# Earlier first max pass: split load of the first key group, column-major max chunks, and half of the first layernorm moved to ScalarE

A Trainium2 kernel in raw Bass, reviewed for correctness before it was run.

## The reference

~~~python
import numpy as np
import jax
import jax.numpy as jnp
def _softmax(x, axis=-1):
    return jax.nn.softmax(x, axis=axis)
def _gelu(x):
    return jax.nn.gelu(x, approximate=True)
def _silu(x):
    return jax.nn.silu(x)
def _sigmoid(x):
    return jax.nn.sigmoid(x)
def _layernorm(x, axis=-1, eps=1e-05):
    m = jnp.mean(x, axis=axis, keepdims=True)
    v = jnp.var(x, axis=axis, keepdims=True)
    return (x - m) / jnp.sqrt(v + eps)
def _scatter_add(tgt, idx, src, axis=0):
    return tgt.at[idx].add(src)
def _segment_sum(src, seg, n):
    return jax.ops.segment_sum(src, seg, n)
kernel_name = 'mk_flamingo_gated_d1_seqx_r4_2399ab'
def setup_inputs(seed: int=0):
    np.random.seed(seed)
    _w = jnp.asarray
    def _rec_inputs():
        import jax
        import jax.numpy as jnp
        _rk = jax.random.key(seed)
        x = 7.22e-05 + 1 * jax.random.normal(jax.random.fold_in(_rk, 1), (1, 2048, 256), jnp.float32)
        _lenS = 2048 - jax.random.randint(jax.random.fold_in(_rk, 7), (1,), 0, max(1, 2048 // 4) + 1, jnp.int32)
        _lenS2 = 1601 - jax.random.randint(jax.random.fold_in(_rk, 8), (1,), 0, max(1, 1601 // 4) + 1, jnp.int32)
        _ctx_768P = jax.random.normal(jax.random.fold_in(_rk, 11), (1, 16, 192), jnp.float32)
        _ctx_768c = jax.random.dirichlet(jax.random.fold_in(_rk, 511), 0.3 * jnp.ones((16,), jnp.float32), (1, 1601))
        _ctx_768t = jnp.einsum('bsk,bkd->bsd', _ctx_768c, _ctx_768P)
        _ctx_768t = _ctx_768t * jax.lax.rsqrt(jnp.mean(jnp.square(_ctx_768t)) + 1e-12) * 0.953939
        ctx_768 = 2.09791e-05 + 1.00001 * (_ctx_768t + 0.3 * jax.random.normal(jax.random.fold_in(_rk, 611), (1, 1601, 192), jnp.float32))
        _g = jax.random.normal(jax.random.fold_in(_rk, 9001), (2, 1), jnp.float32)
        _g = jnp.sign(_g) * jnp.maximum(jnp.abs(_g), 1.0) + (_g == 0) * 1.0
        g_xattn = _g[0]
        g_ffn = _g[1]
        return (x, ctx_768, g_xattn, g_ffn)
    x, ctx_768, g_xattn, g_ffn = _rec_inputs()
    def _L0_xattn_setup():
        import jax, jax.numpy as jnp
        import numpy as np
        IN_DIM = 256
        CTX_DIM = 192
        NUM_HEADS = 16
        HEAD_DIM = IN_DIM // NUM_HEADS
        SCALE = 1.0 / float(np.sqrt(HEAD_DIM))
        key = jax.random.key(seed)
        ks = jax.random.split(key, 10)
        B, NQ, NKV = (8, 256, 128)
        s_in = 1.0 / float(np.sqrt(IN_DIM))
        s_ctx = 1.0 / float(np.sqrt(CTX_DIM))
        return {'x': jax.random.normal(ks[0], (B, NQ, IN_DIM), dtype=jnp.float32), 'context': jax.random.normal(ks[1], (B, NKV, CTX_DIM), dtype=jnp.float32), 'Wq': jax.random.normal(ks[2], (IN_DIM, IN_DIM), dtype=jnp.float32) * s_in, 'bq': jax.random.normal(ks[3], (IN_DIM,), dtype=jnp.float32) * 0.01, 'Wk': jax.random.normal(ks[4], (IN_DIM, CTX_DIM), dtype=jnp.float32) * s_ctx, 'bk': jax.random.normal(ks[5], (IN_DIM,), dtype=jnp.float32) * 0.01, 'Wv': jax.random.normal(ks[6], (IN_DIM, CTX_DIM), dtype=jnp.float32) * s_ctx, 'bv': jax.random.normal(ks[7], (IN_DIM,), dtype=jnp.float32) * 0.01, 'Wo': jax.random.normal(ks[8], (IN_DIM, IN_DIM), dtype=jnp.float32) * s_in, 'bo': jax.random.normal(ks[9], (IN_DIM,), dtype=jnp.float32) * 0.01}
    _L0_xattn_all = _L0_xattn_setup()
    _L0_xattn_in = {k: v for k, v in _L0_xattn_all.items() if k in ('Wq', 'bq', 'Wk', 'bk', 'Wv', 'bv', 'Wo', 'bo')}
    del _L0_xattn_all
    def _L0_ffn_setup():
        import jax, jax.numpy as jnp
        import numpy as np
        QMAX = 127.0
        def _ste_round(v):
            return v + jax.lax.stop_gradient(jnp.round(v) - v)
        def _act_fake_quant(x, clip_factor):
            scale = jax.nn.sigmoid(clip_factor) * jnp.max(jnp.abs(x)) / QMAX
            return jnp.clip(_ste_round(x / scale), -QMAX - 1.0, QMAX) * scale
        def _weight_fake_quant(w):
            scale = jnp.max(jnp.abs(w), axis=1, keepdims=True) / QMAX
            return jnp.clip(_ste_round(w / scale), -QMAX - 1.0, QMAX) * scale
        key = jax.random.key(seed)
        k1, k2, k3, k4 = jax.random.split(key, 4)
        B, S, H, I = (8, 2048, 256, 704)
        return {'x': jax.random.normal(k1, (B, S, H), dtype=jnp.float32), 'clip_x': jnp.full((1,), 4.0, dtype=jnp.float32), 'clip_down': jnp.full((1,), 4.0, dtype=jnp.float32), 'w_gate': jax.random.normal(k2, (I, H), dtype=jnp.float32) * 0.02, 'w_up': jax.random.normal(k3, (I, H), dtype=jnp.float32) * 0.02, 'w_down': jax.random.normal(k4, (H, I), dtype=jnp.float32) * 0.02}
    _L0_ffn_all = _L0_ffn_setup()
    _L0_ffn_in = {k: v for k, v in _L0_ffn_all.items() if k in ('clip_x', 'clip_down', 'w_gate', 'w_up', 'w_down')}
    del _L0_ffn_all
    return {'x': x, 'ctx_768': ctx_768, 'g_xattn': g_xattn, 'g_ffn': g_ffn, 'L0_xattn_Wq': _L0_xattn_in['Wq'], 'L0_xattn_bq': _L0_xattn_in['bq'], 'L0_xattn_Wk': _L0_xattn_in['Wk'], 'L0_xattn_bk': _L0_xattn_in['bk'], 'L0_xattn_Wv': _L0_xattn_in['Wv'], 'L0_xattn_bv': _L0_xattn_in['bv'], 'L0_xattn_Wo': _L0_xattn_in['Wo'], 'L0_xattn_bo': _L0_xattn_in['bo'], 'L0_ffn_clip_x': _L0_ffn_in['clip_x'], 'L0_ffn_clip_down': _L0_ffn_in['clip_down'], 'L0_ffn_w_gate': _L0_ffn_in['w_gate'], 'L0_ffn_w_up': _L0_ffn_in['w_up'], 'L0_ffn_w_down': _L0_ffn_in['w_down']}
def reference(x, ctx_768, g_xattn, g_ffn, L0_xattn_Wq, L0_xattn_bq, L0_xattn_Wk, L0_xattn_bk, L0_xattn_Wv, L0_xattn_bv, L0_xattn_Wo, L0_xattn_bo, L0_ffn_clip_x, L0_ffn_clip_down, L0_ffn_w_gate, L0_ffn_w_up, L0_ffn_w_down):
    import jax
    import jax.numpy as jnp
    def _L0_xattn_ref(x, context, Wq, bq, Wk, bk, Wv, bv, Wo, bo):
        import jax, jax.numpy as jnp
        import numpy as np
        IN_DIM = 256
        CTX_DIM = 192
        NUM_HEADS = 16
        HEAD_DIM = IN_DIM // NUM_HEADS
        SCALE = 1.0 / float(np.sqrt(HEAD_DIM))
        q = x @ Wq.T + bq
        k = context @ Wk.T + bk
        v = context @ Wv.T + bv
        B, NQ, _ = q.shape
        NKV = k.shape[1]
        q = q.reshape(B, NQ, NUM_HEADS, HEAD_DIM)
        k = k.reshape(B, NKV, NUM_HEADS, HEAD_DIM)
        v = v.reshape(B, NKV, NUM_HEADS, HEAD_DIM)
        attn = jnp.einsum('bihd,bjhd->bhij', q, k) * SCALE
        attn = jax.nn.softmax(attn, axis=-1)
        out = jnp.einsum('bhij,bjhd->bihd', attn, v)
        out = out.reshape(B, NQ, IN_DIM)
        return out @ Wo.T + bo
    def _L0_ffn_ref(x, clip_x, clip_down, w_gate, w_up, w_down):
        import jax, jax.numpy as jnp
        import numpy as np
        QMAX = 127.0
        def _ste_round(v):
            return v + jax.lax.stop_gradient(jnp.round(v) - v)
        def _act_fake_quant(x, clip_factor):
            scale = jax.nn.sigmoid(clip_factor) * jnp.max(jnp.abs(x)) / QMAX
            return jnp.clip(_ste_round(x / scale), -QMAX - 1.0, QMAX) * scale
        def _weight_fake_quant(w):
            scale = jnp.max(jnp.abs(w), axis=1, keepdims=True) / QMAX
            return jnp.clip(_ste_round(w / scale), -QMAX - 1.0, QMAX) * scale
        xq = _act_fake_quant(x, clip_x[0])
        gate = jnp.einsum('bsh,ih->bsi', xq, _weight_fake_quant(w_gate))
        up = jnp.einsum('bsh,ih->bsi', xq, _weight_fake_quant(w_up))
        h = _act_fake_quant(jax.nn.silu(gate) * up, clip_down[0])
        return jnp.einsum('bsi,hi->bsh', h, _weight_fake_quant(w_down))
    x = x + jnp.tanh(g_xattn[0]) * _L0_xattn_ref(_layernorm(x, axis=-1), ctx_768, L0_xattn_Wq, L0_xattn_bq, L0_xattn_Wk, L0_xattn_bk, L0_xattn_Wv, L0_xattn_bv, L0_xattn_Wo, L0_xattn_bo)
    x = x + jnp.tanh(g_ffn[0]) * _L0_ffn_ref(_layernorm(x, axis=-1), L0_ffn_clip_x, L0_ffn_clip_down, L0_ffn_w_gate, L0_ffn_w_up, L0_ffn_w_down)
    return x
_drawn_inputs = setup_inputs
def setup_inputs(seed=0):
    import zlib
    import numpy as np
    out = dict(_drawn_inputs(seed))
    spreads = {}
    factors = {'L0_xattn_bq': 43.75, 'L0_xattn_bk': 64.0, 'L0_xattn_bv': 8.0, 'L0_xattn_bo': 7.62}
    for name, (base, spread) in spreads.items():
        noise = np.random.default_rng([zlib.crc32(name.encode()), seed]).standard_normal(out[name].shape)
        drawn = base * np.exp(spread * noise) if base else spread * noise
        out[name] = jnp.asarray(drawn.astype(out[name].dtype))
    for name, factor in factors.items():
        out[name] = (out[name] * factor).astype(out[name].dtype)
    return out
~~~

## The kernel before

This version passed the check below.

Parts that the change does not touch are left out, as marked.

~~~python
from contextlib import ExitStack
import numpy as np
import concourse.bass as bass
from concourse import mybir
F32 = mybir.dt.float32
BF16 = mybir.dt.bfloat16
ALU = mybir.AluOpType
ACT = mybir.ActivationFunctionType
AX = mybir.AxisListType
I32 = mybir.dt.int32
RMAX = bass.bass_isa.ReduceOp.max
P = 128
NQ, D = 2048, 256
NK, DC = 1601, 192
HEADS, HD = 16, 16
SCALE = 1.0 / float(np.sqrt(HD))
FF = 704
EPS = 1e-5
QMAX = 127.0
MAGIC = 1.5 * 2.0 ** 23
TOK = NQ // P
QB = 512
NB = NQ // QB
GH = 4
NG = HEADS // GH
KT = -(-NK // P)
KLAST = NK - (KT - 1) * P
TERMS = 6
SHIFT = TERMS * HD
QROWS = SHIFT + 3
K_PART = [2, 1, 0, 1, 0, 0]
Q_RUNS = [3, 2, 1]
PSLOTS = 4
ROOT_GUESS = 1597463007.0
WARM, WARM_LOAD, WARM_X, WARM_H = 14, 54, 44, 48
LAG = 2
PRING = 4
HALVES = D // P
CC = DC // 2
KCH = [(0, 401), (401, 400), (801, 400), (1201, 400)]
IT = -(-FF // P)
ILAST = FF - (IT - 1) * P
QT = QB // P
TILES = GH * QT
MAIN = NK // 512
TAIL0 = MAIN * 512
CHUNKS = [([i], r) for i in range(TILES) for r in range(MAIN)]
CHUNKS += [(list(range(a, b)), MAIN) for a, b in ((0, 6), (6, 11), (11, TILES))]
NCH = len(CHUNKS)
EARLY = 24
SOON = 7
MXR, SCR = 4, 3
def chunk_plan():
    plan = []
    for s in range(KT):
        who, s, n, total, first = (1, s, SOON, NCH - EARLY, EARLY) if s < SOON else (2, s - SOON, KT - SOON, EARLY, 0)
        plan.append([(who, first + c) for c in range(total * s // n, total * (s + 1) // n)])
    return plan
PLAN = chunk_plan()
def extra_plan():
    plan = {}
    for t in range(12):
# ... lines 63 to 68 left out
EXTRA = extra_plan()
EXTRAS = [e for at in sorted(EXTRA) for e in EXTRA[at]]
LASTP = EXTRAS.index(("p", 0))
# ... lines 72 to 79 left out
def build(nc, x, ctxT, WqT, WkT, WvT, WoP, bq, bk, bv, bo, wg, wu, wd, g_x, g_f, clip_x, clip_d, out):
    with ExitStack() as ctx:
        sb = lambda name, shape, dt=F32: ctx.enter_context(nc.sbuf_tensor(name, shape, dt))
        sem = lambda name: ctx.enter_context(nc.semaphore(name))
        x_sb = sb("x_sb", [P, TOK, D])
        KSf = sb("KSf", [P, HEADS * NK // 2])
        KS = KSf[:, :].bitcast(BF16).rearrange("p (h n) -> p h n", h=HEADS)
        QS = sb("QS", [P, NG, GH, QB], BF16)
        V = sb("V", [P, KT, HEADS, 2 * HD])
        probs = sb("probs", [P, PRING, GH, QB])
        big = sb("big", [P, 4 * NQ])
        OT = big[:, 0:2 * NQ].rearrange("p (a n) -> p a n", a=2)
# ... lines 92 to 98 left out
        bk_sb = sb("bk_sb", [P, HALVES])
        mx = sb("mx", [P, 2, TILES, MAIN + 1])
        hmx = sb("hmx", [P, 32])
        nm = sb("nm", [P, 32])
        nmT = sb("nmT", [P, 32])
        nmr = sb("nmr", [P, 32])
        nparts = sb("nparts", [P, 3, 32], BF16)
        U = sb("U", [P, 2, QB])
        UT = sb("UT", [P, QB])
        rs = sb("rs", [P, QB // 32])
        R = sb("R", [P, QB])
        stats = sb("stats", [P, TOK, 6])
        mv = sb("mv", [P, TOK, 2])
        std = sb("std", [P, TOK])
        root = sb("root", [P, 3, TOK])
        far = sb("far", [P, 3, TOK])
        rstd = sb("rstd", [P, TOK])
        eps_sb = sb("eps_sb", [P, 1])
        magic = sb("magic", [P, 1])
        unmagic = sb("unmagic", [P, 1])
        scal = sb("scal", [P, 24])
        w_f = xn[:, 0:IT, :]
        wint = xn[:].rearrange("p t d -> p (t d)")[:, IT * D:IT * D + 3 * IT * D // 2].bitcast(BF16).rearrange(
            "p (w i d) -> p w i d", w=3, i=IT)
        wsc = sb("wsc", [P, 3, IT])
        winv = sb("winv", [P, 3, IT])
        PS = ctx.enter_context(nc.psum_tensor("PS", [P, 8, 512], F32))
        pw = probs[:].rearrange("p a b n -> p (a b n)")
        pf = pw[:, 0:2048].rearrange("p (s n) -> p s n", s=PSLOTS)
        pres = pw[:, 2048:4096].rearrange("p (s n) -> p s n", s=PSLOTS)
        parts = pw[:, 4096:7168].bitcast(BF16).rearrange("p (s k n) -> p s k n", s=PSLOTS, k=3)
        wq_sb = pw[:, 7168:7680].rearrange("p (a m) -> p a m", a=HALVES)
        wka, wkb = pw[0:CC, 7680:7936], pw[0:CC, 7936:8192]
        ctxa, ctxb = big[0:CC, 4096:4096 + NK], big[0:CC + 1, 5700:5700 + NK]
        wva, wvb = big[0:CC, 7302:7558], big[0:CC + 1, 7558:7814]
        ctxx = V[:].rearrange("p a b c -> p (a b c)")
# ... lines 135 to 142 left out
        wdT = qs[:, 2 * HALVES * FF:2 * HALVES * FF + IT * D].rearrange("p (i d) -> p i d", i=IT)
        qsf = qs[:, 2 * HALVES * FF + IT * D:3 * GH * QB].bitcast(F32)
        hq = big[:, 0:IT * NQ // 2].bitcast(BF16).rearrange("p (i n) -> p i n", i=IT)
        upb = ctxx[:, 4 * QB:8 * QB].rearrange("p (r n) -> p r n", r=4)
        silu = ctxx[:, 0:4 * QB].rearrange("p (r n) -> p r n", r=4)
        diag = qsf[:, 0:D].rearrange("p (a n) -> p a n", a=2)
        ones = qsf[:, D:D + P]
        wrow = qsf[:, D + P:2 * D + P]
        (TGX, TGF, CX, CD, AMAX, AALL, SX, INVX, HMAX, HALL, SH, INVH, SIGX, SIGD, EX, ED, DUMMY) = range(17)
        col = lambda c: scal[:, c:c + 1]
        q_scr = nc.dram_tensor("q_scr", [HEADS, 3, HD, NQ], BF16, kind="Internal").ap()
        k_scr = nc.dram_tensor("k_scr", [3, HEADS, HD, NK], BF16, kind="Internal").ap()
        m_scr = nc.dram_tensor("m_scr", [3, GH * QB], BF16, kind="Internal").ap()
        x_in = [sem(f"x_in{i}") for i in range(4)]
        ctx_in, wk_in, wq_in, bq_in, wv_in = (sem("ctx_in"), sem("wk_in"), sem("wq_in"), sem("bq_in"), sem("wv_in"))
        wo_in, small_in = (sem("wo_in"), sem("small_in"))
        consts = sem("consts")
        stat_ch, st2, far_ch, u_ch, nm_ch = (sem("stat_ch"), sem("st2"), sem("far_ch"), sem("u_ch"), sem("nm_ch"))
        var_ready, std_ready, rstd_ready, xn_ready = (sem("var_ready"), sem("std_ready"), sem("rstd_ready"), sem("xn_ready"))
        mm_done, evac = (sem("mm_done"), sem("evac"))
        parts_out = [sem(f"parts_out{i}") for i in range(PSLOTS)]
        res_done, mid_cast, parts_done = (sem("res_done"), sem("mid_cast"), sem("parts_done"))
        k_in = [sem(f"k_in{i}") for i in range(NG)]
        q_in = [sem(f"q_in{i}") for i in range(NG)]
        ones_in = sem("ones_in")
        mx_scores, mx_reduced, nparts_ready, m_out, shift_in = (sem("mx_scores"), sem("mx_reduced"), sem("nparts_ready"), sem("m_out"), sem("shift_in"))
        scores, exp_done, probs_free = (sem("scores"), sem("exp_done"), sem("probs_free"))
        u_ready, r_ready, u_free, odd_moved, odd_free = (sem("u_ready"), sem("r_ready"), sem("u_free"), sem("odd_moved"), sem("odd_free"))
        tanh_ready, sig_ready, bias_ch, bias_done = (sem("tanh_ready"), sem("sig_ready"), sem("bias_ch"), sem("bias_done"))
        wload, wmax, wq_ch, wint_ready, diag_ready = (sem("wload"), sem("wmax"), sem("wq_ch"), sem("wint_ready"), sem("diag_ready"))
        extra_mm, extra_done = (sem("extra_mm"), sem("extra_done"))
        o_mm, x2_ready, var2, std2, xn2_ready = (sem("o_mm"), sem("x2_ready"), sem("var2"), sem("std2"), sem("xn2_ready"))
        scales_ready = sem("scales_ready")
        amax_ready, amax_all, sc_ready, f_u, f_xq = (sem("amax_ready"), sem("amax_all"), sem("sc_ready"), sem("f_u"), sem("f_xq"))
        tr_mm, turned_act, turned_dve = (sem("tr_mm"), sem("turned_act"), sem("turned_dve"))
        gu_mm, silu_ready, up_ready, h_pool, h_ready = (sem("gu_mm"), sem("silu_ready"), sem("up_ready"), sem("h_pool"), sem("h_ready"))
        table_in = sem("table_in")
        hmax_ready, hmax_all, sch_ready, hu_ready, hp_ready = (sem("hmax_ready"), sem("hmax_all"), sem("sch_ready"), sem("hu_ready"), sem("hp_ready"))
        hl_ready, hq_ready = (sem("hl_ready"), sem("hq_ready"))
        d_mm, y_tmp, y_ready, y_last, stored = (sem("d_mm"), sem("y_tmp"), sem("y_ready"), sem("y_last"), sem("stored"))
        START = [("k", 0, 0), ("t", 0, 0), ("t", 1, 0), ("k", 0, 1), ("q", 0, 0), ("k", 0, 2), ("k", 0, 3)]
        FIRST = len(START)
        LATER = [("q", 1, 0)] + [("k", 1, c) for c in range(4)]
        for n in range(1, NB):
            LATER += [("t", 0, n), ("t", 1, n), ("q", 0, n), ("q", 1, n)]
        VALUES = [("v", kt, 0) for kt in range(KT)]
        START += LATER + VALUES
        SB = 4
        HOST = 5
        at = {e: i for i, e in enumerate(START)}
        PARTED = [e for e in START if e[0] in "kq"]
# ... lines 194 to 196 left out
        LENT, LOWERED = 3, 2
        OWN = 2
        POOLED = [k for k in range(NB * IT - 2) if k % 3 != 2]
# ... lines 200 to 214 left out
        def _(sp):
            for n in range(4):
                if n == 1:
                    sp.dma_start(ctxa[:, :], ctxT[0:CC, :]).then_inc(ctx_in, 16)
                    sp.dma_start(ctxb[0:CC, :], ctxT[CC:DC, :]).then_inc(ctx_in, 16)
                    sp.dma_start(wq_sb[:, :, :], WqT.rearrange("(a p) m -> p a m", p=P)).then_inc(wq_in, 16)
                sp.dma_start(x_sb[:, 4 * n:4 * n + 4, :], x[512 * n:512 * n + 512, :].rearrange("(t p) d -> p t d", p=P)).then_inc(x_in[n], 16)
            sp.dma_start(wva[:, :], WvT[0:CC, :]).then_inc(wv_in, 16)
            sp.dma_start(wvb[0:CC, :], WvT[CC:DC, :]).then_inc(wv_in, 16)
# ... lines 224 to 228 left out
            sp.wait_ge(consts, 5)
            sp.dma_start(KS[SHIFT:QROWS, 1:HEADS, :], KS[SHIFT:QROWS, 0:1, :].to_broadcast([3, HEADS - 1, NK])).then_inc(ones_in, 16)
            def parts_to_dram(i, ps=range(3)):
                kind, m, c = PARTED[i]
                w = width(PARTED[i])
                if kind == "k":
                    if 2 in ps:
                        sp.wait_ge(parts_done, i + 1)
                        dst = k_scr.rearrange("s h d n -> (h d) s n")[P * m:P * m + P, :, KCH[c][0]:KCH[c][0] + w]
                        sp.dma_start(dst, parts[:, i % PSLOTS, :, 0:w]).then_inc(parts_out[i % PSLOTS], 16)
                    return
                for p in ps:
                    sp.wait_ge((evac, mid_cast, parts_done)[p], (at[PARTED[i]] if p == 0 else i) + 1)
                    sp.dma_start(q_scr[8 * m:8 * m + 8, p, :, QB * c:QB * c + w], parts[:, i % PSLOTS, p, 0:w]).then_inc(parts_out[i % PSLOTS], 16)
            def all_in_dram(n, first=0):
                for r in range(PSLOTS):
                    last = max([i for i in range(first, n) if i % PSLOTS == r], default=None)
                    if last is not None:
                        sp.wait_ge(parts_out[r], stored_by(r, last + 1))
            def load_k(g):
                for t in range(TERMS):
                    sp.dma_start(KS[HD * t:HD * t + HD, GH * g:GH * g + GH, :],
                                 k_scr[K_PART[t], GH * g:GH * g + GH].rearrange("h d n -> d h n")).then_inc(k_in[g], 16)
            def load_q(b, g):
                r0 = 0
                for n in Q_RUNS:
                    sp.dma_start(QS[r0:r0 + HD * n, g, :, :],
                                 q_scr[GH * g:GH * g + GH, 0:n, :, bass.ds(b * QB, QB)].rearrange("h s d n -> (s d) h n")).then_inc(q_in[g], 16)
                    r0 += HD * n
            def shift(b, g):
                n = group(b, g)
                sp.wait_ge(nparts_ready, n + 1)
                for a in range(4):
                    sp.dma_start(m_scr.rearrange("s (c a r) -> a c s r", c=16, a=4)[a], nparts[32 * a:32 * a + 16, :, :]).then_inc(m_out, 16)
                sp.wait_ge(m_out, 64 * n + 64)
                sp.dma_start(QS[SHIFT:SHIFT + 3, g, :, :], m_scr.rearrange("s (h n) -> s h n", h=GH)).then_inc(shift_in, 16)
                sp.wait_ge(shift_in, 16 * n + 16)
            q0 = part_at[("q", 0, 0)]
            for i in range(HOST):
                parts_to_dram(i)
            all_in_dram(q0 + 1, q0)
            load_q(0, 0)
            all_in_dram(HOST)
            load_k(0)
            load_q(0, 1)
            load_k(1)
            for i in range(HOST, len(PARTED)):
                parts_to_dram(i)
            shift(0, 0)
            all_in_dram(len(PARTED))
            for g in (2, 3):
                load_q(0, g)
                load_k(g)
            def body(b, last):
                for g in range(NG):
                    if not (last and g == NG - 1):
                        shift(b + (g + 1) // NG, (g + 1) % NG)
                    if not last:
                        sp.wait_ge(scores, 52 * group(b, g) + 52)
                        load_q(b + 1, g)
                    if g % 2 and not (last and g == NG - 1):
                        sp.wait_ge(u_free, group(b, g) + 3)
                        for j in range(GH):
                            sp.dma_start(OT[32 * j + HD:32 * j + 2 * HD, g // 2, bass.ds(b * QB, QB)],
                                         OdT[32 * j:32 * j + HD, g // 2, :]).then_inc(odd_moved, 16)
                        sp.wait_ge(odd_moved, 64 * (2 * b + g // 2) + 64)
                        sp.sem_inc(odd_free, 1)
# ... lines 296 to 298 left out
            for t in range(TOK):
                if t < TOK - 4:
                    sp.wait_ge(y_ready, t + 1)
                else:
                    sp.wait_ge(y_last, t - TOK + 5)
                sp.dma_start(out[P * t:P * t + P, :], xn[:, t, :]).then_inc(stored, 16)
            sp.wait_ge(stored, 16 * TOK)
        @block.gpsimd
        def _(pool):
# ... lines 308 to 346 left out
            def round_weight(w):
# ... lines 348 to 350 left out
                for i in range(nt):
                    pool.tensor_scalar(wv[:, i, :], wv[:, i, :], winv[:, w, i:i + 1], MAGIC, ALU.mult, ALU.add).then_inc(wq_ch, 1)
                pool.wait_ge(wq_ch, done + nt)
                pool.tensor_scalar(wv, wv, MAGIC + QMAX, MAGIC - QMAX - 1, ALU.min, ALU.max).then_inc(wq_ch, 1)
                pool.wait_ge(wq_ch, done + nt + 1)
                pool.tensor_scalar(wi, wv, -MAGIC, 1.0, ALU.add, ALU.mult).then_inc(wint_ready, 1)
                pool.wait_ge(wint_ready, w + 1)
            pool.wait_ge(evac, at[("t", 1, NB - 1)] + 1)
            pool.wait_ge(parts_done, len(PARTED))
            const(11, pool.memset(w_f[ILAST:P, IT - 1, :], 1.0))
            load_weight(0)
            pool.wait_ge(tanh_ready, 2)
            pool.wait_ge(xn_ready, TOK)
            pool.tensor_scalar(bo_sb[:, :], bo_sb[:, :], col(TGX), 0.0, ALU.mult, ALU.add).then_inc(bias_ch, 1)
            pool.wait_ge(bias_ch, 1)
            for t in range(TOK):
                pool.tensor_tensor(x_sb[:, t, :], x_sb[:, t, :], bo_sb[:, :], ALU.add).then_inc(bias_done, 1)
            pool.wait_ge(parts_done, len(PARTED))
            round_weight(0)
            load_weight(1)
            def outputs(b, last):
                for g in range(NG):
                    n = group(b, g)
                    if last and g == NG - 1:
                        break
                    pool.wait_ge(r_ready, n + 1)
# ... lines 377 to 379 left out
                    else:
                        dst = OT[:, g // 2, bass.ds(b * QB, QB)]
                    pool.tensor_tensor(dst, U[:, g % 2, :], R[:, :], ALU.mult).then_inc(u_free, 1)
                    if last and g == 1:
                        round_weight(1)
# ... lines 385 to 392 left out
            for k in POOLED:
                n, i = k // IT, k % IT
                r = irows(i)
                pool.wait_ge(up_ready, pooled(k))
                pool.tensor_tensor(hid[0:r, i, QB * n:QB * n + QB], silu[0:r, k % 4, :], upb[0:r, k % 4, :], ALU.mult).then_inc(h_pool, 1)
                if r < P:
                    pool.wait_ge(h_pool, pooled(k))
# ... lines 400 to 402 left out
            for n in range(1, NB):
                h = hid[:, LENT:IT - 1, QB * n:QB * n + QB]
                pool.tensor_scalar(h, h, col(INVH), MAGIC, ALU.mult, ALU.add).then_inc(hp_ready, 1)
            for t in range(TOK - 4):
                pool.wait_ge(y_tmp, t + 1)
                pool.tensor_tensor(xn[:, t, :], xn[:, t, :], x_sb[:, t, :], ALU.add).then_inc(y_ready, 1)
        @block.scalar
        def _(act):
# ... lines 411 to 414 left out
            def sqrt_var(n):
                act.wait_ge(var_ready, 4 * n + 4)
                act.activation(std[:, 4 * n:4 * n + 4], mv[:, 4 * n:4 * n + 4, 1], ACT.Sqrt, bias=eps_sb[:, 0:1]).then_inc(std_ready, 1)
            def middle(k):
                w = width(PARTED[k])
                s = k % PSLOTS
                act.wait_ge(res_done, k + 1)
                act.activation(parts[:, s, 1, 0:w], pres[:, s, 0:w], ACT.Identity).then_inc(mid_cast, 1)
            act.wait_ge(consts, 3)
            for i, e in enumerate(START):
                kind, m, c = e
                src = PS[:, i % SB, :]
                if i == 0:
                    sqrt_var(0)
                if i == FIRST:
                    for n in range(1, 4):
                        sqrt_var(n)
                    act.wait_ge(small_in, 80)
                    act.activation(col(TGX), col(TGX), ACT.Tanh).then_inc(tanh_ready, 1)
                    act.activation(col(TGF), col(TGF), ACT.Tanh).then_inc(tanh_ready, 1)
                    act.activation(scal[:, EX:EX + 2], scal[:, CX:CX + 2], ACT.Exp, scale=-1.0).then_inc(sig_ready, 1)
                act.wait_ge(mm_done, i + 1)
                if kind == "t":
                    act.activation(xnT[:, m, QB * c:QB * c + QB], src, ACT.Identity).then_inc(evac, 1)
                elif kind == "v":
                    r = rows(m)
                    act.activation(V[0:r, m, :, 0:HD], src[0:r, 0:D].rearrange("p (h d) -> p h d", h=HEADS), ACT.Identity).then_inc(evac, 1)
                else:
                    w = width(e)
                    bias = (bk_sb if kind == "k" else bq_sb)[:, m:m + 1]
                    k = part_at[e]
                    s = k % PSLOTS
                    if i == 0:
                        act.wait_ge(bq_in, 32)
                    if k >= PSLOTS:
                        act.wait_ge(parts_out[s], stored_by(s, k))
                    act.activation(parts[:, s, 0, 0:w], src[:, 0:w], ACT.Identity, bias=bias)
                    act.activation(pf[:, s, 0:w], src[:, 0:w], ACT.Identity, bias=bias).then_inc(evac, 1)
                    if k > HOST:
                        middle(k - 1)
                    if k == len(PARTED) - 1:
                        middle(k)
            def output_out(b, g):
                n = group(b, g)
                act.wait_ge(probs_free, KT * n + KT + PRING)
                act.wait_ge(u_free, n + 1)
                act.activation(U[:, g % 2, :], PS[:, SCR, :], ACT.Identity).then_inc(u_ready, 1)
            def exps(b, g, kt, between=None):
                n = group(b, g)
# ... lines 464 to 466 left out
                for j in range(GH):
                    if j == 2 and between:
                        output_out(*between)
                    act.wait_ge(scores, 4 * q + j + 1)
                    act.activation(probs[0:r, (KT * g + kt) % PRING, j, :], PS[0:r, score_bank(g, GH * kt + j), :], ACT.Exp, scale=SCALE).then_inc(exp_done, 1)
            for r in range(PSLOTS):
                act.wait_ge(parts_out[r], stored_by(r, len(PARTED)))
# ... lines 474 to 487 left out
            act.wait_ge(var2, TOK)
            act.activation(std[:, TOK - 4:TOK], mv[:, TOK - 4:TOK, 1], ACT.Sqrt, bias=eps_sb[:, 0:1]).then_inc(std2, 1)
            act.activation(col(DUMMY), eps_sb[:, 0:1], ACT.Silu).then_inc(table_in, 1)
            act.wait_ge(sc_ready, 1)
            act.wait_ge(xn2_ready, 1)
            def turned_x(n):
                act.wait_ge(tr_mm, n + 1)
                act.activation(xqT[:, :, QB * n:QB * n + QB], PS[:, 4 + n, :].bitcast(BF16).rearrange("p (a q) -> p a q", a=HALVES),
                               ACT.Identity).then_inc(turned_act, 1)
            for n in (1, 3):
                if n == 3:
                    act.wait_ge(xn2_ready, 2)
                act.activation(xn2(n), xn2(n), ACT.Identity, scale=col(INVX), bias=magic[:, 0:1]).then_inc(f_u, 1)
            for n in range(2):
                turned_x(n)
            act.wait_ge(scales_ready, 1)
            for k in range(NB * IT):
# ... lines 505 to 507 left out
                if k >= 4:
                    tile_formed(act, k - 4)
                act.activation(silu[0:r, k % 4, :], PS[0:r, 2 * (k % 4), :], ACT.Silu, scale=winv[0:r, 0, i:i + 1]).then_inc(silu_ready, 1)
                if k in POOLED:
                    act.activation(upb[0:r, k % 4, :], PS[0:r, 2 * (k % 4) + 1, :], ACT.Identity, scale=winv[0:r, 1, i:i + 1]).then_inc(up_ready, 1)
            act.wait_ge(sch_ready, 1)
            def round_h(n, r, i0, i1):
                h = hid[0:r, i0:i1, QB * n:QB * n + QB]
                act.activation(h, h, ACT.Identity, scale=scal[0:r, INVH:INVH + 1], bias=magic[0:r, 0:1]).then_inc(hu_ready, 1)
            def lower_clip_h(n, r, i0, i1):
                act.activation(hq[0:r, i0:i1, QB * n:QB * n + QB], hid[0:r, i0:i1, QB * n:QB * n + QB], ACT.Relu,
                               bias=unmagic[0:r, 0:1]).then_inc(hl_ready, 1)
            for n in range(NB):
                i0, i1 = (OWN, IT - 1) if n == 0 else (0, LENT)
# ... lines 522 to 528 left out
        def _(pe):
            def start_tile(i):
                kind, m, c = e = START[i]
                dst = PS[:, i % SB, :]
                if i >= SB:
                    pe.wait_ge(evac, i - SB + 1)
                if kind == "k":
                    if i == 0:
                        pe.wait_ge(ctx_in, 32)
                        pe.wait_ge(wk_in, 32)
                    c0, w = KCH[c]
                    pe.matmul(dst[:, 0:w], wka[:, P * m:P * m + P], ctxa[:, c0:c0 + w], start=True, stop=False)
                    mm = pe.matmul(dst[:, 0:w], wkb[:, P * m:P * m + P], ctxb[0:CC, c0:c0 + w], start=False, stop=True)
                elif kind == "t":
                    if m == 0:
                        pe.wait_ge(xn_ready, 4 * c + 4)
                    if m == 0 and c == 0:
                        pe.wait_ge(consts, 2)
                    for t in range(4):
                        mm = pe.transpose(dst[:, P * t:P * t + P], xn[:, 4 * c + t, P * m:P * m + P], ident[:, :])
                elif kind == "q":
                    if m == 0 and c == 0:
                        pe.wait_ge(wq_in, 16)
                    pe.wait_ge(evac, at[("t", 1, c)] + 1)
                    for a in range(HALVES):
                        mm = pe.matmul(dst[:, :], wq_sb[:, a, P * m:P * m + P], xnT[:, a, QB * c:QB * c + QB], start=(a == 0), stop=(a == 1))
                else:
                    if m == 0:
# ... lines 557 to 564 left out
                    pe.matmul(PS[:, bank, 0:P], ident[:, :], ident[:, :], start=True, stop=True)
            pe.wait_ge(consts, 2)
            keep_warm(WARM, 7)
            for i in range(FIRST):
                start_tile(i)
            keep_warm(WARM_LOAD, 7)
            def max_chunk(b, g, c):
                n = group(b, g)
                tiles, r = CHUNKS[c]
                if c == 0:
                    pe.wait_ge(k_in[g], 96)
                    pe.wait_ge(q_in[g], 48 * b + 48)
                pe.wait_ge(mx_reduced, NCH * n + c + 1)
                bank = 4 + (NCH * g + c) % MXR
                w = 512 if r < MAIN else NK - TAIL0
                for k, i in enumerate(tiles):
                    j, t = i // QT, i % QT
                    mm = pe.matmul(PS[:, bank, k * w:k * w + w], QS[0:SHIFT, g, j, P * t:P * t + P], KS[0:SHIFT, GH * g + j, 512 * r:512 * r + w],
                                   start=True, stop=True)
                mm.then_inc(mx_scores, 1)
            def qk(b, g, kt, j):
                n = group(b, g)
                if kt == 0 and j == 0:
                    pe.wait_ge(shift_in, 16 * n + 16)
                r = rows(kt)
                i = GH * kt + j
                if not (isinstance(n, int) and n == 0 and i < SCR):
                    pe.wait_ge(exp_done, 4 * KT * n + i + 1 - score_back(g, i))
                pe.matmul(PS[0:r, score_bank(g, i), :], KS[0:QROWS, GH * g + j, P * kt:P * kt + r], QS[0:QROWS, g, j, :],
                          start=True, stop=True).then_inc(scores, 1)
            def pv(b, g, kt):
# ... lines 596 to 730 left out
        def _(dve):
            chained = [0]
            def link(ins):
                chained[0] += 1
                ins.then_inc(stat_ch, 1)
                dve.wait_ge(stat_ch, chained[0])
            def stats_of(n):
                dve.wait_ge(x_in[n], 16)
                for t in range(4 * n, 4 * n + 4):
                    chained[0] += 1
                    dve.bn_stats(stats[:, t, :], x_sb[:, t, :]).then_inc(stat_ch, 1)
                dve.wait_ge(stat_ch, chained[0])
                for t in range(4 * n, 4 * n + 4):
                    dve.bn_aggr(mv[:, t, :], stats[:, t, :]).then_inc(var_ready, 1)
            def inverse_root(n):
                dve.wait_ge(std_ready, n + 1)
                dve.reciprocal(rstd[:, 4 * n:4 * n + 4], std[:, 4 * n:4 * n + 4]).then_inc(rstd_ready, 1)
            def normalise(n):
                inverse_root(n)
                dve.wait_ge(rstd_ready, n + 1)
                for t in range(4 * n, 4 * n + 4):
                    dve.tensor_scalar(xn[:, t, :], x_sb[:, t, :], mv[:, t, 0:1], rstd[:, t:t + 1], ALU.subtract, ALU.mult).then_inc(xn_ready, 1)
            def cut(i, step):
                if not 0 <= i < HOST:
                    return
                w = width(PARTED[i])
                s = i % PSLOTS
                if step == 0:
                    dve.wait_ge(evac, at[PARTED[i]] + 1)
                    if i >= PSLOTS:
                        dve.wait_ge(parts_done, i - PSLOTS + 1)
                    dve.tensor_tensor(pres[:, s, 0:w], pf[:, s, 0:w], parts[:, s, 0, 0:w], ALU.subtract).then_inc(res_done, 1)
                elif step == 1:
                    dve.wait_ge(res_done, i + 1)
                    dve.tensor_copy(parts[:, s, 1, 0:w], pres[:, s, 0:w]).then_inc(mid_cast, 1)
                else:
                    dve.wait_ge(mid_cast, i + 1)
                    dve.tensor_tensor(parts[:, s, 2, 0:w], pres[:, s, 0:w], parts[:, s, 1, 0:w], ALU.subtract).then_inc(parts_done, 1)
            stats_of(0)
            normalise(0)
            for i in range(HOST + 1):
                cut(i, 0)
                cut(i - 1, 2)
                cut(i, 1)
            for n in range(1, 4):
                stats_of(n)
            for n in range(1, 4):
                normalise(n)
            dve.sem_inc(probs_free, PRING)
            dve.sem_inc(u_free, 2)
            dve.sem_inc(u_ready, 1)
            dve.sem_inc(odd_free, 2)
            dve.sem_inc(mx_reduced, MXR)
            dve.wait_ge(consts, 7)
            def weight_scales(w):
                nt = IT if w < 2 else 2
                wv = w_f[:, :, :] if w < 2 else w_f.rearrange("p a b -> p (a b)")[:, 0:2 * FF].rearrange("p (a b) -> p a b", a=2)
                dve.wait_ge(wload, (32, 64, 80)[w])
                link(dve.tensor_reduce(wsc[:, w, 0:nt], wv, AX.X, ALU.max, apply_absolute_value=True))
                link(dve.tensor_scalar(wsc[:, w, 0:nt], wsc[:, w, 0:nt], 1.0 / QMAX, None, ALU.mult))
                dve.reciprocal(winv[:, w, 0:nt], wsc[:, w, 0:nt]).then_inc(wmax, 1)
            def reduce_chunk(b, g, c):
                n = group(b, g)
                tiles, r = CHUNKS[c]
                bank = PS[:, 4 + (NCH * g + c) % MXR, :]
                dve.wait_ge(mx_scores, NCH * n + c + 1)
                i, w = tiles[0], NK - TAIL0
                src = bank if r < MAIN else bank[:, 0:len(tiles) * w].rearrange("p (i k) -> p i k", k=w)
                dve.tensor_reduce(mx[:, g % 2, i:i + len(tiles), r], src, AX.X, ALU.max).then_inc(mx_reduced, 1)
                if c == NCH - 1:
                    dve.wait_ge(mx_reduced, NCH * n + NCH + MXR)
                    dve.tensor_reduce(nm[:, 0:TILES], mx[:, g % 2, :, :], AX.X, ALU.max, negate=True).then_inc(nm_ch, 1)
                    dve.wait_ge(nm_ch, 5 * n + 1)
                    dve.transpose(nmT[:, :], nm[:, :]).then_inc(nm_ch, 1)
# ... lines 805 to 843 left out
            def x_after(t, src):
                dve.scalar_tensor_tensor(x_sb[:, t, :], src, col(TGX), x_sb[:, t, :], ALU.mult, ALU.add).then_inc(x2_ready, 1)
            def x_stats(t):
                dve.wait_ge(x2_ready, t + 1)
                dve.bn_stats(stats[:, t, :], x_sb[:, t, :]).then_inc(st2, 1)
            def x_ends(t0, t1):
                dve.tensor_reduce(far[:, 0, t0:t1], x_sb[:, t0:t1, :], AX.X, ALU.max).then_inc(far_ch, 1)
                dve.tensor_reduce(far[:, 1, t0:t1], x_sb[:, t0:t1, :], AX.X, ALU.min).then_inc(far_ch, 1)
            def extra(e):
                kind, k = EXTRAS[e]
# ... lines 854 to 859 left out
                if kind == "o":
# ... lines 861 to 864 left out
                    dve.wait_ge(st2, k + 1)
                    dve.bn_aggr(mv[:, k, :], stats[:, k, :]).then_inc(var2, 1)
                    if k == TOK - 5:
                        dve.wait_ge(var2, TOK - 4)
                elif kind == "d":
                    dve.tensor_copy(wrow, bank[:, 0:D]).then_inc(extra_done, 1)
                elif k < 8:
                    w, a, part = k // 4, (k // 2) % 2, k % 2
                    n0, n1 = ((0, 512), (512, FF))[part]
                    if k == 0:
                        dve.wait_ge(scores, 4 * KT * (NB * NG - 1))
                    dve.tensor_copy(wT[:, w, a, n0:n1], src[:, 0:n1 - n0]).then_inc(extra_done, 1)
                else:
                    r = irows(k - 8)
# ... lines 879 to 881 left out
            def body(b, last):
                done = 0
                for g in range(NG):
# ... lines 885 to 906 left out
                    dve.wait_ge(u_ch, 2 * n + 1)
                    dve.reciprocal(rs[:, :], UT[:, HD:QB:32]).then_inc(u_ch, 1)
                    dve.wait_ge(u_ch, 2 * n + 2)
                    dve.wait_ge(u_free, n + 2)
# ... lines 911 to 915 left out
            dve.wait_ge(odd_free, 2 * NB)
            dve.tensor_tensor(OdT[:, 1, :], U[:, 1, :], R[:, :], ALU.mult).then_inc(u_free, 1)
            dve.wait_ge(sig_ready, 1)
            link(dve.tensor_scalar(scal[:, EX:EX + 2], scal[:, EX:EX + 2], 1.0, None, ALU.add))
# ... lines 920 to 926 left out
            for t in range(TOK - 4, TOK):
                dve.wait_ge(st2, t + 1)
                dve.bn_aggr(mv[:, t, :], stats[:, t, :]).then_inc(var2, 1)
            x_ends(TOK - 4, TOK)
            dve.wait_ge(var2, TOK)
# ... lines 932 to 944 left out
            def round_x(n):
                chained[0] += 1
                dve.tensor_scalar(xn2(n), xn2(n), col(INVX), MAGIC, ALU.mult, ALU.add).then_inc(stat_ch, 1)
            def clip_x(n):
                if n % 2:
# ... lines 950 to 955 left out
            clip_x(0)
            dve.tensor_scalar(winv[:, 0:2, :], wsc[:, 0:2, :], col(SX), None, ALU.mult).then_inc(scales_ready, 1)
            clip_x(1)
            round_x(2)
# ... lines 960 to 967 left out
            BACK = 2
            for k in range(NB * IT + BACK):
                if k < NB * IT and k not in POOLED:
# ... lines 971 to 973 left out
                    dve.scalar_tensor_tensor(hid[0:r, i, QB * n:QB * n + QB], PS[0:r, 2 * (k % 4) + 1, :], winv[0:r, 1, i:i + 1],
                                             silu[0:r, k % 4, :], ALU.mult, ALU.mult).then_inc(h_ready, 1)
                if k >= BACK:
                    q = k - BACK
# ... lines 978 to 987 left out
            def round_h(n, i0, i1):
                chained[0] += 1
                h = hid[:, i0:i1, QB * n:QB * n + QB]
                dve.tensor_scalar(h, h, col(INVH), MAGIC, ALU.mult, ALU.add).then_inc(stat_ch, 1)
                dve.wait_ge(stat_ch, chained[0])
            def clip_h(n):
# ... lines 994 to 1009 left out
            def scaled(n):
                for t in range(4 * n, 4 * n + 4):
                    dve.wait_ge(d_mm, t + 1)
                    dve.tensor_tensor(xn[:, t, :], PS[:, t % 6, 0:D], wrow, ALU.mult).then_inc(y_tmp, 1)
                    if n == NB - 1:
                        dve.wait_ge(y_tmp, t + 1)
                        dve.tensor_tensor(xn[:, t, :], xn[:, t, :], x_sb[:, t, :], ALU.add).then_inc(y_last, 1)
            round_h(0, 0, OWN)
            clip_h(0)
# ... lines 1019 to 1032 left out
def kernel(**inputs):
# ... lines 1034 to 1050 left out
    aps = [nc.dram_tensor("in_" + k, v.shape, _mybir.dt.from_np(v.dtype), kind="ExternalInput").ap() for k, v in laid.items()]
    out = nc.dram_tensor("out", (2048, 256), _mybir.dt.float32, kind="ExternalOutput").ap()
# ... lines 1053 to 1056 left out
~~~

## The change

The change shortens the path to the first attention group. Max chunks are reordered so that all sixteen query tiles go through one 512-column key block before the next. The first group's keys are therefore loaded in two column ranges, and TensorE can start on columns 0 to 1023 while the rest are still being stored and loaded. The normalisation of token tiles 8 to 15 moves from VectorE to ScalarE as `rstd * x + shift1`, with `shift1 = -mean * rstd`, so the two engines share that work.

~~~diff
--- before.py
+++ after.py
@@ -43,11 +43,12 @@
 QT = QB // P
 TILES = GH * QT
 MAIN = NK // 512
 TAIL0 = MAIN * 512
-CHUNKS = [([i], r) for i in range(TILES) for r in range(MAIN)]
+CHUNKS = [([i], r) for r in range(MAIN) for i in range(TILES)]
 CHUNKS += [(list(range(a, b)), MAIN) for a, b in ((0, 6), (6, 11), (11, TILES))]
 NCH = len(CHUNKS)
+KSPLIT = 1024
 EARLY = 24
 SOON = 7
 MXR, SCR = 4, 3
 def chunk_plan():
@@ -112,8 +113,9 @@
         std = sb("std", [P, TOK])
         root = sb("root", [P, 3, TOK])
         far = sb("far", [P, 3, TOK])
         rstd = sb("rstd", [P, TOK])
+        shift1 = sb("shift1", [P, TOK])
         eps_sb = sb("eps_sb", [P, 1])
         magic = sb("magic", [P, 1])
         unmagic = sb("unmagic", [P, 1])
         scal = sb("scal", [P, 24])
@@ -157,8 +159,9 @@
         ctx_in, wk_in, wq_in, bq_in, wv_in = (sem("ctx_in"), sem("wk_in"), sem("wq_in"), sem("bq_in"), sem("wv_in"))
         wo_in, small_in = (sem("wo_in"), sem("small_in"))
         consts = sem("consts")
         stat_ch, st2, far_ch, u_ch, nm_ch = (sem("stat_ch"), sem("st2"), sem("far_ch"), sem("u_ch"), sem("nm_ch"))
+        shift_ready, xn_act = (sem("shift_ready"), sem("xn_act"))
         var_ready, std_ready, rstd_ready, xn_ready = (sem("var_ready"), sem("std_ready"), sem("rstd_ready"), sem("xn_ready"))
         mm_done, evac = (sem("mm_done"), sem("evac"))
         parts_out = [sem(f"parts_out{i}") for i in range(PSLOTS)]
         res_done, mid_cast, parts_done = (sem("res_done"), sem("mid_cast"), sem("parts_done"))
@@ -244,12 +247,12 @@
                 for r in range(PSLOTS):
                     last = max([i for i in range(first, n) if i % PSLOTS == r], default=None)
                     if last is not None:
                         sp.wait_ge(parts_out[r], stored_by(r, last + 1))
-            def load_k(g):
+            def load_k(g, n0=0, n1=NK):
                 for t in range(TERMS):
-                    sp.dma_start(KS[HD * t:HD * t + HD, GH * g:GH * g + GH, :],
-                                 k_scr[K_PART[t], GH * g:GH * g + GH].rearrange("h d n -> d h n")).then_inc(k_in[g], 16)
+                    sp.dma_start(KS[HD * t:HD * t + HD, GH * g:GH * g + GH, n0:n1],
+                                 k_scr[K_PART[t], GH * g:GH * g + GH, :, n0:n1].rearrange("h d n -> d h n")).then_inc(k_in[g], 16)
             def load_q(b, g):
                 r0 = 0
                 for n in Q_RUNS:
                     sp.dma_start(QS[r0:r0 + HD * n, g, :, :],
@@ -267,10 +270,12 @@
             for i in range(HOST):
                 parts_to_dram(i)
             all_in_dram(q0 + 1, q0)
             load_q(0, 0)
+            all_in_dram(HOST - 1)
+            load_k(0, 0, KSPLIT)
             all_in_dram(HOST)
-            load_k(0)
+            load_k(0, KSPLIT, NK)
             load_q(0, 1)
             load_k(1)
             for i in range(HOST, len(PARTED)):
                 parts_to_dram(i)
@@ -359,9 +364,10 @@
             pool.wait_ge(parts_done, len(PARTED))
             const(11, pool.memset(w_f[ILAST:P, IT - 1, :], 1.0))
             load_weight(0)
             pool.wait_ge(tanh_ready, 2)
-            pool.wait_ge(xn_ready, TOK)
+            pool.wait_ge(xn_ready, 8)
+            pool.wait_ge(xn_act, 8)
             pool.tensor_scalar(bo_sb[:, :], bo_sb[:, :], col(TGX), 0.0, ALU.mult, ALU.add).then_inc(bias_ch, 1)
             pool.wait_ge(bias_ch, 1)
             for t in range(TOK):
                 pool.tensor_tensor(x_sb[:, t, :], x_sb[:, t, :], bo_sb[:, :], ALU.add).then_inc(bias_done, 1)
@@ -428,8 +434,12 @@
                     sqrt_var(0)
                 if i == FIRST:
                     for n in range(1, 4):
                         sqrt_var(n)
+                    for n in (2, 3):
+                        act.wait_ge(shift_ready, n - 1)
+                        for t in range(4 * n, 4 * n + 4):
+                            act.activation(xn[:, t, :], x_sb[:, t, :], ACT.Identity, scale=rstd[:, t:t + 1], bias=shift1[:, t:t + 1]).then_inc(xn_act, 1)
                     act.wait_ge(small_in, 80)
                     act.activation(col(TGX), col(TGX), ACT.Tanh).then_inc(tanh_ready, 1)
                     act.activation(col(TGF), col(TGF), ACT.Tanh).then_inc(tanh_ready, 1)
                     act.activation(scal[:, EX:EX + 2], scal[:, CX:CX + 2], ACT.Exp, scale=-1.0).then_inc(sig_ready, 1)
@@ -540,9 +550,12 @@
                     pe.matmul(dst[:, 0:w], wka[:, P * m:P * m + P], ctxa[:, c0:c0 + w], start=True, stop=False)
                     mm = pe.matmul(dst[:, 0:w], wkb[:, P * m:P * m + P], ctxb[0:CC, c0:c0 + w], start=False, stop=True)
                 elif kind == "t":
                     if m == 0:
-                        pe.wait_ge(xn_ready, 4 * c + 4)
+                        if c < 2:
+                            pe.wait_ge(xn_ready, 4 * c + 4)
+                        else:
+                            pe.wait_ge(xn_act, 4 * c - 4)
                     if m == 0 and c == 0:
                         pe.wait_ge(consts, 2)
                     for t in range(4):
                         mm = pe.transpose(dst[:, P * t:P * t + P], xn[:, 4 * c + t, P * m:P * m + P], ident[:, :])
@@ -573,8 +586,10 @@
                 tiles, r = CHUNKS[c]
                 if c == 0:
                     pe.wait_ge(k_in[g], 96)
                     pe.wait_ge(q_in[g], 48 * b + 48)
+                if g == 0 and c == TILES * KSPLIT // 512:
+                    pe.wait_ge(k_in[0], 192)
                 pe.wait_ge(mx_reduced, NCH * n + c + 1)
                 bank = 4 + (NCH * g + c) % MXR
                 w = 512 if r < MAIN else NK - TAIL0
                 for k, i in enumerate(tiles):
@@ -741,14 +756,15 @@
                     dve.bn_stats(stats[:, t, :], x_sb[:, t, :]).then_inc(stat_ch, 1)
                 dve.wait_ge(stat_ch, chained[0])
                 for t in range(4 * n, 4 * n + 4):
                     dve.bn_aggr(mv[:, t, :], stats[:, t, :]).then_inc(var_ready, 1)
+            RORD = {0: 1, 2: 2, 3: 3, 1: 4}
             def inverse_root(n):
                 dve.wait_ge(std_ready, n + 1)
                 dve.reciprocal(rstd[:, 4 * n:4 * n + 4], std[:, 4 * n:4 * n + 4]).then_inc(rstd_ready, 1)
             def normalise(n):
                 inverse_root(n)
-                dve.wait_ge(rstd_ready, n + 1)
+                dve.wait_ge(rstd_ready, RORD[n])
                 for t in range(4 * n, 4 * n + 4):
                     dve.tensor_scalar(xn[:, t, :], x_sb[:, t, :], mv[:, t, 0:1], rstd[:, t:t + 1], ALU.subtract, ALU.mult).then_inc(xn_ready, 1)
             def cut(i, step):
                 if not 0 <= i < HOST:
@@ -771,12 +787,18 @@
             for i in range(HOST + 1):
                 cut(i, 0)
                 cut(i - 1, 2)
                 cut(i, 1)
-            for n in range(1, 4):
-                stats_of(n)
-            for n in range(1, 4):
-                normalise(n)
+                if i == 0:
+                    stats_of(1)
+            stats_of(2)
+            stats_of(3)
+            for n in (2, 3):
+                inverse_root(n)
+                dve.wait_ge(rstd_ready, RORD[n])
+                dve.scalar_tensor_tensor(shift1[:, 4 * n:4 * n + 4], mv[:, 4 * n:4 * n + 4, 0], -1.0, rstd[:, 4 * n:4 * n + 4],
+                                         ALU.mult, ALU.mult).then_inc(shift_ready, 1)
+            normalise(1)
             dve.sem_inc(probs_free, PRING)
             dve.sem_inc(u_free, 2)
             dve.sem_inc(u_ready, 1)
             dve.sem_inc(odd_free, 2)
~~~

## The check

The check is the build for the chip, then a run in the instruction-level simulator with its race detector on. The run must end, and the outputs must be finite and agree with the reference within bounds. The ways it can end:

A. it passes
B. a data race: two accesses to the same memory (SBUF, PSUM or DRAM) that nothing orders, a PSUM bank conflict among them
C. a semaphore race: a wait that different increments can meet, or an increment or clear that is not ordered with a wait and can change what the wait sees
D. deadlock or hang: instructions wait on each other for ever, whether the build finds the cycle, the simulator stops, or the run times out
E. NaN or inf turns up in an output or on the way
F. wrong values: finite, but they differ from the reference by more than the check allows
G. a read of memory that was never written or still holds another tile's data, or an access out of bounds
H. the build refuses the kernel: no space, an operand or instruction that the hardware rules do not allow, or a check of the builder such as low-precision accumulation
I. the chip stops the program with an error

## The review, before the run

**Split key load (riskiest).** `load_k` issues six DMAs, one per term, each adding 16 to `k_in[g]`. For group 0 it now runs twice, giving 96 and then 192 on the same semaphore.

SP's order is `load_k(0, 0, KSPLIT)`, `all_in_dram(HOST)`, `load_k(0, KSPLIT, NK)`. The only wait between the two is on `parts_out`, which covers stores into `k_scr`. Nothing on SP waits for `k_in[0]` to reach 96 before the second six are issued.

Part 4's store is already in flight when the first half is issued, because `for i in range(HOST): parts_to_dram(i)` runs first. The gap is therefore short. Each first-half DMA moves 16 × 4 × 1024 bf16 values, 128 KiB, so up to twelve DMAs can be in flight on one semaphore.

TensorE starts on `pe.wait_ge(k_in[g], 96)`, meaning "the first half has landed". The value 96 can also come from a mixture, for example five first-half DMAs plus one second-half DMA, or partial counts of several. The Trainium skill's page on DMA says that DMAs on one queue do not complete in order. It also says that two in flight on one semaphore can satisfy an intermediate wait early.

The matmul on `KS[0:SHIFT, ..., 512*r:512*r+w]` is then unordered against a first-half write. The later wait for 192 is a full total and is sound; the 96 is not.

The rest of the kernel avoids this pattern. `x_in` has four semaphores, and `parts_out` has one per slot. `q_in[g]` is reloaded only after `scores` proves that TensorE passed its wait. A separate semaphore for the second half, or an SP wait for 96 between the halves, would close it.

**DRAM side of the split: safe.** `PARTED` begins k0, k1, q0, k2, k3. `all_in_dram(4)` covers key columns 0 to 1200, which is enough for 1024. The `parts_out[0] >= 16` wait is unambiguous, because ScalarE fills slot 0 for part 4 only after that count. Part 4 writes columns 1201 onward, disjoint from the first-half read.

**Chunk order: safe.** There are 48 single-tile chunks and three tails, so `NCH` stays 51. `c == TILES * KSPLIT // 512` is 32, the first chunk with r = 2, starting at column 1024. `mx` is indexed by tile and r, so order does not matter. Bank rotation uses only g and c.

**Layernorm counts: safe.**
- `rstd_ready` rises in the order 0, 2, 3, 1, which `RORD` matches.
- `shift_ready` gives 1 and 2 for n = 2 and 3, matching `n - 1`.
- `xn_ready` totals 8. TensorE waits 4 and 8 on it, then 4 and 8 on `xn_act`.
- The pool waits for both totals before it changes `x_sb`.

**Layernorm ordering: safe.** `mv` reaches the `shift1` instruction through ScalarE's `var_ready` wait and `std_ready`. `rstd` is waited for before `shift1`. ScalarE's read of `x_sb` inherits VectorE's `x_in` wait through `shift_ready`. The pool overwrites `xn` with weights only after the last transpose's `evac`.

**Deadlock: none found.** All `sqrt_var` calls precede the `shift_ready` waits. VectorE's cuts need only the first seven evacuations, which precede `FIRST`. `stats_of(1)` needs only a DMA issued at the start.

**Build and numerics.** `shift1` adds 64 bytes per partition and there are two more semaphores. SBUF looks nearly full, but the addition is small. The fused scale and bias differs from subtract-then-multiply only by rounding.

Least trust: `k_in[0]` at 96. An ambiguous semaphore wait is the direct report; the resulting unordered `KS` access is the alternative.

A 12%, B 9%, C 72%, D 2%, E 0.5%, F 1.5%, G 1%, H 1.5%, I 0.5%

Forecast: C

## The result

The version failed with a semaphore race.

~~~text
SemaphoreRace: PE (I-2716) waits for semaphore $132 k_in0 >= 96, which can be met by SP (I-92) (incremented it to 16), SP (I-93) (incremented it to 32), SP (I-94) (incremented it to 48), SP (I-95) (incremented it to 64), SP (I-96) (incremented it to 80), SP (I-97) (incremented it to 96) and also by SP (I-97) (incremented it to 96), SP (I-102) (incremented it to 112), SP (I-103) (incremented it to 128), SP (I-104) (incremented it to 144), SP (I-105) (incremented it to 160), SP (I-106) (incremented it to 176): on hardware the wait may pass after either.
~~~

## The repair

A later version passed the same check. Against the failing version:

~~~diff
--- before.py
+++ after.py
@@ -161,19 +161,19 @@
         consts = sem("consts")
         stat_ch, st2, far_ch, u_ch, nm_ch = (sem("stat_ch"), sem("st2"), sem("far_ch"), sem("u_ch"), sem("nm_ch"))
         shift_ready, xn_act = (sem("shift_ready"), sem("xn_act"))
         var_ready, std_ready, rstd_ready, xn_ready = (sem("var_ready"), sem("std_ready"), sem("rstd_ready"), sem("xn_ready"))
         mm_done, evac = (sem("mm_done"), sem("evac"))
         parts_out = [sem(f"parts_out{i}") for i in range(PSLOTS)]
         res_done, mid_cast, parts_done = (sem("res_done"), sem("mid_cast"), sem("parts_done"))
         k_in = [sem(f"k_in{i}") for i in range(NG)]
         q_in = [sem(f"q_in{i}") for i in range(NG)]
-        ones_in = sem("ones_in")
+        ones_in, k_rest = sem("ones_in"), sem("k_rest")
         mx_scores, mx_reduced, nparts_ready, m_out, shift_in = (sem("mx_scores"), sem("mx_reduced"), sem("nparts_ready"), sem("m_out"), sem("shift_in"))
         scores, exp_done, probs_free = (sem("scores"), sem("exp_done"), sem("probs_free"))
         u_ready, r_ready, u_free, odd_moved, odd_free = (sem("u_ready"), sem("r_ready"), sem("u_free"), sem("odd_moved"), sem("odd_free"))
         tanh_ready, sig_ready, bias_ch, bias_done = (sem("tanh_ready"), sem("sig_ready"), sem("bias_ch"), sem("bias_done"))
         wload, wmax, wq_ch, wint_ready, diag_ready = (sem("wload"), sem("wmax"), sem("wq_ch"), sem("wint_ready"), sem("diag_ready"))
         extra_mm, extra_done = (sem("extra_mm"), sem("extra_done"))
         o_mm, x2_ready, var2, std2, xn2_ready = (sem("o_mm"), sem("x2_ready"), sem("var2"), sem("std2"), sem("xn2_ready"))
         scales_ready = sem("scales_ready")
         amax_ready, amax_all, sc_ready, f_u, f_xq = (sem("amax_ready"), sem("amax_all"), sem("sc_ready"), sem("f_u"), sem("f_xq"))
@@ -242,22 +242,22 @@
                     return
                 for p in ps:
                     sp.wait_ge((evac, mid_cast, parts_done)[p], (at[PARTED[i]] if p == 0 else i) + 1)
                     sp.dma_start(q_scr[8 * m:8 * m + 8, p, :, QB * c:QB * c + w], parts[:, i % PSLOTS, p, 0:w]).then_inc(parts_out[i % PSLOTS], 16)
             def all_in_dram(n, first=0):
                 for r in range(PSLOTS):
                     last = max([i for i in range(first, n) if i % PSLOTS == r], default=None)
                     if last is not None:
                         sp.wait_ge(parts_out[r], stored_by(r, last + 1))
-            def load_k(g, n0=0, n1=NK):
+            def load_k(g, n0=0, n1=NK, done=None):
                 for t in range(TERMS):
                     sp.dma_start(KS[HD * t:HD * t + HD, GH * g:GH * g + GH, n0:n1],
-                                 k_scr[K_PART[t], GH * g:GH * g + GH, :, n0:n1].rearrange("h d n -> d h n")).then_inc(k_in[g], 16)
+                                 k_scr[K_PART[t], GH * g:GH * g + GH, :, n0:n1].rearrange("h d n -> d h n")).then_inc(done or k_in[g], 16)
             def load_q(b, g):
                 r0 = 0
                 for n in Q_RUNS:
                     sp.dma_start(QS[r0:r0 + HD * n, g, :, :],
                                  q_scr[GH * g:GH * g + GH, 0:n, :, bass.ds(b * QB, QB)].rearrange("h s d n -> (s d) h n")).then_inc(q_in[g], 16)
                     r0 += HD * n
             def shift(b, g):
                 n = group(b, g)
                 sp.wait_ge(nparts_ready, n + 1)
@@ -268,19 +268,19 @@
                 sp.wait_ge(shift_in, 16 * n + 16)
             q0 = part_at[("q", 0, 0)]
             for i in range(HOST):
                 parts_to_dram(i)
             all_in_dram(q0 + 1, q0)
             load_q(0, 0)
             all_in_dram(HOST - 1)
             load_k(0, 0, KSPLIT)
             all_in_dram(HOST)
-            load_k(0, KSPLIT, NK)
+            load_k(0, KSPLIT, NK, k_rest)
             load_q(0, 1)
             load_k(1)
             for i in range(HOST, len(PARTED)):
                 parts_to_dram(i)
             shift(0, 0)
             all_in_dram(len(PARTED))
             for g in (2, 3):
                 load_q(0, g)
                 load_k(g)
@@ -582,19 +582,19 @@
                 start_tile(i)
             keep_warm(WARM_LOAD, 7)
             def max_chunk(b, g, c):
                 n = group(b, g)
                 tiles, r = CHUNKS[c]
                 if c == 0:
                     pe.wait_ge(k_in[g], 96)
                     pe.wait_ge(q_in[g], 48 * b + 48)
                 if g == 0 and c == TILES * KSPLIT // 512:
-                    pe.wait_ge(k_in[0], 192)
+                    pe.wait_ge(k_rest, 96)
                 pe.wait_ge(mx_reduced, NCH * n + c + 1)
                 bank = 4 + (NCH * g + c) % MXR
                 w = 512 if r < MAIN else NK - TAIL0
                 for k, i in enumerate(tiles):
                     j, t = i // QT, i % QT
                     mm = pe.matmul(PS[:, bank, k * w:k * w + w], QS[0:SHIFT, g, j, P * t:P * t + P], KS[0:SHIFT, GH * g + j, 512 * r:512 * r + w],
                                    start=True, stop=True)
                 mm.then_inc(mx_scores, 1)
             def qk(b, g, kt, j):
~~~

## Which parts matter

Each of these was run through the same check:

- only the part of the repair at lines 170 to 170 (from `ones_in = sem("ones_in")`) of the failing version: failed with a semaphore race, as before
- only the part of the repair at lines 251 to 254 (from `def load_k(g, n0=0, n1=NK):`) of the failing version: failed with a semaphore race, as before
- the repair without its part at lines 277 to 277 (from `load_k(0, KSPLIT, NK)`) of the failing version: failed with a semaphore race, as before
- the repair without its part at lines 591 to 591 (from `pe.wait_ge(k_in[0], 192)`) of the failing version: deadlocked ("DeadlockException: Deadlock detected! / simulate(): machine quiescent with 27 timeline(s) still parked — deadlock: /   core 0 I-140: parked on SemWait { wait: SyncWait { sync_type: semaphore, id: 130, ant_name: Some("mid_cast"), wait_mode: sem_ge_imm, wait_value: Some(12), wait_reg: None }, receive_overhead_ns: 0 }")

## Why

**The fault.** Two batches of DMAs that can be in flight together share one semaphore, and TensorE waits for a count that is only half of their total. `load_k` issues six DMAs (`for t in range(TERMS)`), each ending in `.then_inc(k_in[g], 16)`. For group 0 the change calls it twice:

`load_k(0, 0, KSPLIT)`
`all_in_dram(HOST)`
`load_k(0, KSPLIT, NK)`

Twelve DMAs now raise `k_in[0]` to 192. At chunk 0, TensorE runs `pe.wait_ge(k_in[g], 96)`, meant as "columns 0 to 1023 have landed". Between the two calls SP waits only on `parts_out`, which counts stores into `k_scr` and `q_scr`. No line makes SP wait for the first six loads before it issues the next six.

**The message.** The first set it lists, I-92 to I-97, is six increments, 16 to 96. By code order these are the first call. The second set is I-97 and I-102 to I-106, also six increments, so also 96. The four numbers missing between I-97 and I-102 fit the four `parts_out` waits of `all_in_dram(HOST)`, one per slot. Five of the second call's six loads plus a single load of the first can therefore satisfy the wait. If partial counts of several loads make up the 96, rows of the six 16-row term blocks of `KS` may not have arrived for the columns that chunks 0 to 31 read.

**The repair.** Line 277, `load_k(0, KSPLIT, NK, k_rest)`, removes the race. After it, `k_in[0]` receives exactly six increments in all, so 96 is its full total and cannot be a mixture. The run of the repair without this line still failed with the semaphore race.

Line 170 (the semaphore) and lines 251 to 254 (the `done` argument) only make that call possible. Each alone failed as before. Leaving out either one by itself was not run.

Line 591, `pe.wait_ge(k_rest, 96)`, is the matching wait. Without it TensorE still asks for `k_in[0] >= 192`, while the semaphore stops at 96.

**The deadlock without line 591.** In code order, SP issues both halves of the load, then `load_q(0, 1)` and `load_k(1)`, and then reaches `parts_to_dram(i)` for `i` from `HOST` on. The printed timeline waits for `mid_cast` at 12. That fits `i` = 11, the part `("q", 1, 1)`, in this loop. TensorE reaches the 192 wait at chunk 32 of group 0, and no DMA remains that could raise `k_in[0]`.

SP would then be waiting for a cast that depends on TensorE's later start tiles. Only one of the 27 parked timelines is printed, and the code that interleaves TensorE's chunks with those tiles is left out. The link from SP back to TensorE is thus inferred from the counts.

**Cure or silence.** This is a cure. Chunks 0 to 31 follow all first-half writes, and the later chunks follow all second-half writes, each through a full total. An SP wait for `k_in[0]` at 96 before the second call should also order the two batches. That was not run, and it could delay the second load.

**Not involved.** The repair leaves the chunk order, `shift1`, `RORD`, `xn_act` and the column split itself unchanged, and that version passed.

The message says the wait "may pass after either". It does not show that the simulated run read `KS` early.

## On a chip

Yes, it can do harm: the Trainium skill's page on DMA says that completion is not in issue order and that two transfers in flight on one semaphore can satisfy an intermediate wait early, with stale data seen on trn2. Here the max pass of the first group could read `KS` bytes not yet loaded. By the lines shown that max only feeds the softmax shift, and `qk` waits for `shift_in`, so how far an output would be off is not shown.

## The review in hindsight

The forecast and the cause were right. The deciding step was to list what SP waits for between the two calls and find that "Nothing on SP waits for `k_in[0]` to reach 96 before the second six are issued." It then treated 96 as a partial total of 192 that a mixture of both batches can reach, and the tool's message shows such a mixture.

The review also rated the ambiguous wait above the resulting `KS` access as the first report, which is what came. Its first proposed cure, a separate semaphore for the second half, is the one the repair used. The areas it closed as safe, namely chunk order, layernorm counts and ordering, and the DRAM side of the split, stayed unchanged in the version that passed.

## What to carry to other kernels

When one load is split so that a consumer can start on the first piece, check whether the pieces share a semaphore and can be in flight together. If they can, a wait for the first piece's count can be met by a mix of completions from both pieces, whatever the issue order. Give each piece its own semaphore and wait for its full total. Move the increments and the waits together: here, redirecting the increments without changing the later wait ended in a deadlock.
